# Full CIN and top-MLP kernel in raw Bass: embedding gathers, two interaction layers pipelined across five engines, and a three-layer tower, with hand-placed semaphores

A Trainium2 kernel in raw Bass, reviewed for correctness before it was run.

## The reference

~~~python
import numpy as np
import jax
import jax.numpy as jnp
def _softmax(x, axis=-1):
    return jax.nn.softmax(x, axis=axis)
def _gelu(x):
    return jax.nn.gelu(x, approximate=True)
def _silu(x):
    return jax.nn.silu(x)
def _sigmoid(x):
    return jax.nn.sigmoid(x)
def _layernorm(x, axis=-1, eps=1e-05):
    m = jnp.mean(x, axis=axis, keepdims=True)
    v = jnp.var(x, axis=axis, keepdims=True)
    return (x - m) / jnp.sqrt(v + eps)
def _scatter_add(tgt, idx, src, axis=0):
    return tgt.at[idx].add(src)
def _segment_sum(src, seg, n):
    return jax.ops.segment_sum(src, seg, n)
kernel_name = 'mk_dlrm_tower_d1_rec_r8_0f9653'
def setup_inputs(seed: int=0):
    np.random.seed(seed)
    _w = jnp.asarray
    def _rec_inputs():
        import jax
        import jax.numpy as jnp
        _tk = jax.random.key(seed)
        dense_ctx = jax.random.normal(jax.random.fold_in(_tk, 190), (2048, 16), jnp.float32)
        ids = jnp.stack([jax.random.randint(jax.random.fold_in(_tk, 200 + f), (2048,), 0, v, jnp.int32) for f, v in enumerate([125000, 12500, 1000, 12500, 12500, 125000, 125000, 1250, 1000, 125000, 1250, 12500, 12500, 125000, 1000, 12500, 1000, 125000, 1250, 12500, 1250, 12500, 1000, 1250, 1000, 12500, 125000, 1250, 1000, 12500, 125000, 125000, 1000, 1250, 1250, 12500, 1000, 12500, 125000])], axis=1)
        tbl_0 = 0.05 * jax.random.normal(jax.random.fold_in(_tk, 500 + 0), (125000, 16), jnp.float32)
        tbl_1 = 0.05 * jax.random.normal(jax.random.fold_in(_tk, 500 + 1), (12500, 16), jnp.float32)
        tbl_2 = 0.05 * jax.random.normal(jax.random.fold_in(_tk, 500 + 2), (1000, 16), jnp.float32)
        tbl_3 = 0.05 * jax.random.normal(jax.random.fold_in(_tk, 500 + 3), (12500, 16), jnp.float32)
        tbl_4 = 0.05 * jax.random.normal(jax.random.fold_in(_tk, 500 + 4), (12500, 16), jnp.float32)
        tbl_5 = 0.05 * jax.random.normal(jax.random.fold_in(_tk, 500 + 5), (125000, 16), jnp.float32)
        tbl_6 = 0.05 * jax.random.normal(jax.random.fold_in(_tk, 500 + 6), (125000, 16), jnp.float32)
        tbl_7 = 0.05 * jax.random.normal(jax.random.fold_in(_tk, 500 + 7), (1250, 16), jnp.float32)
        tbl_8 = 0.05 * jax.random.normal(jax.random.fold_in(_tk, 500 + 8), (1000, 16), jnp.float32)
        tbl_9 = 0.05 * jax.random.normal(jax.random.fold_in(_tk, 500 + 9), (125000, 16), jnp.float32)
        tbl_10 = 0.05 * jax.random.normal(jax.random.fold_in(_tk, 500 + 10), (1250, 16), jnp.float32)
        tbl_11 = 0.05 * jax.random.normal(jax.random.fold_in(_tk, 500 + 11), (12500, 16), jnp.float32)
        tbl_12 = 0.05 * jax.random.normal(jax.random.fold_in(_tk, 500 + 12), (12500, 16), jnp.float32)
        tbl_13 = 0.05 * jax.random.normal(jax.random.fold_in(_tk, 500 + 13), (125000, 16), jnp.float32)
        tbl_14 = 0.05 * jax.random.normal(jax.random.fold_in(_tk, 500 + 14), (1000, 16), jnp.float32)
        tbl_15 = 0.05 * jax.random.normal(jax.random.fold_in(_tk, 500 + 15), (12500, 16), jnp.float32)
        tbl_16 = 0.05 * jax.random.normal(jax.random.fold_in(_tk, 500 + 16), (1000, 16), jnp.float32)
        tbl_17 = 0.05 * jax.random.normal(jax.random.fold_in(_tk, 500 + 17), (125000, 16), jnp.float32)
        tbl_18 = 0.05 * jax.random.normal(jax.random.fold_in(_tk, 500 + 18), (1250, 16), jnp.float32)
        tbl_19 = 0.05 * jax.random.normal(jax.random.fold_in(_tk, 500 + 19), (12500, 16), jnp.float32)
        tbl_20 = 0.05 * jax.random.normal(jax.random.fold_in(_tk, 500 + 20), (1250, 16), jnp.float32)
        tbl_21 = 0.05 * jax.random.normal(jax.random.fold_in(_tk, 500 + 21), (12500, 16), jnp.float32)
        tbl_22 = 0.05 * jax.random.normal(jax.random.fold_in(_tk, 500 + 22), (1000, 16), jnp.float32)
        tbl_23 = 0.05 * jax.random.normal(jax.random.fold_in(_tk, 500 + 23), (1250, 16), jnp.float32)
        tbl_24 = 0.05 * jax.random.normal(jax.random.fold_in(_tk, 500 + 24), (1000, 16), jnp.float32)
        tbl_25 = 0.05 * jax.random.normal(jax.random.fold_in(_tk, 500 + 25), (12500, 16), jnp.float32)
        tbl_26 = 0.05 * jax.random.normal(jax.random.fold_in(_tk, 500 + 26), (125000, 16), jnp.float32)
        tbl_27 = 0.05 * jax.random.normal(jax.random.fold_in(_tk, 500 + 27), (1250, 16), jnp.float32)
        tbl_28 = 0.05 * jax.random.normal(jax.random.fold_in(_tk, 500 + 28), (1000, 16), jnp.float32)
        tbl_29 = 0.05 * jax.random.normal(jax.random.fold_in(_tk, 500 + 29), (12500, 16), jnp.float32)
        tbl_30 = 0.05 * jax.random.normal(jax.random.fold_in(_tk, 500 + 30), (125000, 16), jnp.float32)
        tbl_31 = 0.05 * jax.random.normal(jax.random.fold_in(_tk, 500 + 31), (125000, 16), jnp.float32)
        tbl_32 = 0.05 * jax.random.normal(jax.random.fold_in(_tk, 500 + 32), (1000, 16), jnp.float32)
        tbl_33 = 0.05 * jax.random.normal(jax.random.fold_in(_tk, 500 + 33), (1250, 16), jnp.float32)
        tbl_34 = 0.05 * jax.random.normal(jax.random.fold_in(_tk, 500 + 34), (1250, 16), jnp.float32)
        tbl_35 = 0.05 * jax.random.normal(jax.random.fold_in(_tk, 500 + 35), (12500, 16), jnp.float32)
        tbl_36 = 0.05 * jax.random.normal(jax.random.fold_in(_tk, 500 + 36), (1000, 16), jnp.float32)
        tbl_37 = 0.05 * jax.random.normal(jax.random.fold_in(_tk, 500 + 37), (12500, 16), jnp.float32)
        tbl_38 = 0.05 * jax.random.normal(jax.random.fold_in(_tk, 500 + 38), (125000, 16), jnp.float32)
        _rk = jax.random.fold_in(_tk, 7)
        W_top1 = 0.0606339 * jax.random.normal(jax.random.fold_in(_tk, 801), (272, 512), jnp.float32)
        W_top2 = 0.0441942 * jax.random.normal(jax.random.fold_in(_tk, 802), (512, 256), jnp.float32)
        W_top3 = 0.0625 * jax.random.normal(jax.random.fold_in(_tk, 803), (256, 1), jnp.float32)
        b_top1 = jnp.zeros((512,), jnp.float32)
        b_top2 = jnp.zeros((256,), jnp.float32)
        return (dense_ctx, ids, tbl_0, tbl_1, tbl_2, tbl_3, tbl_4, tbl_5, tbl_6, tbl_7, tbl_8, tbl_9, tbl_10, tbl_11, tbl_12, tbl_13, tbl_14, tbl_15, tbl_16, tbl_17, tbl_18, tbl_19, tbl_20, tbl_21, tbl_22, tbl_23, tbl_24, tbl_25, tbl_26, tbl_27, tbl_28, tbl_29, tbl_30, tbl_31, tbl_32, tbl_33, tbl_34, tbl_35, tbl_36, tbl_37, tbl_38, W_top1, b_top1, W_top2, b_top2, W_top3)
    dense_ctx, ids, tbl_0, tbl_1, tbl_2, tbl_3, tbl_4, tbl_5, tbl_6, tbl_7, tbl_8, tbl_9, tbl_10, tbl_11, tbl_12, tbl_13, tbl_14, tbl_15, tbl_16, tbl_17, tbl_18, tbl_19, tbl_20, tbl_21, tbl_22, tbl_23, tbl_24, tbl_25, tbl_26, tbl_27, tbl_28, tbl_29, tbl_30, tbl_31, tbl_32, tbl_33, tbl_34, tbl_35, tbl_36, tbl_37, tbl_38, W_top1, b_top1, W_top2, b_top2, W_top3 = _rec_inputs()
    def _L0_rec_setup():
        import jax, jax.numpy as jnp
        import numpy as np
        B, M, D = (1024, 39, 16)
        S1, S2 = (128, 128)
        def _cin_layer(x0, xk, W, b):
            out = jnp.einsum('bhd,bmd,shm->bsd', xk, x0, W) + b[None, :, None]
            return jax.nn.relu(out)
        key = jax.random.key(seed)
        k0, k1, k2 = jax.random.split(key, 3)
        x0 = jax.random.normal(k0, (B, M, D), dtype=jnp.float32)
        W1 = jax.random.normal(k1, (S1, M, M), dtype=jnp.float32) * 0.05
        b1 = jnp.zeros((S1,), dtype=jnp.float32)
        W2 = jax.random.normal(k2, (S2, S1, M), dtype=jnp.float32) * 0.05
        b2 = jnp.zeros((S2,), dtype=jnp.float32)
        return {'x0': x0, 'W1': W1, 'b1': b1, 'W2': W2, 'b2': b2}
    _L0_rec_all = _L0_rec_setup()
    _L0_rec_in = {k: v for k, v in _L0_rec_all.items() if k in ('W1', 'b1', 'W2', 'b2')}
    del _L0_rec_all
    return {'dense_ctx': dense_ctx, 'ids': ids, 'tbl_0': tbl_0, 'tbl_1': tbl_1, 'tbl_2': tbl_2, 'tbl_3': tbl_3, 'tbl_4': tbl_4, 'tbl_5': tbl_5, 'tbl_6': tbl_6, 'tbl_7': tbl_7, 'tbl_8': tbl_8, 'tbl_9': tbl_9, 'tbl_10': tbl_10, 'tbl_11': tbl_11, 'tbl_12': tbl_12, 'tbl_13': tbl_13, 'tbl_14': tbl_14, 'tbl_15': tbl_15, 'tbl_16': tbl_16, 'tbl_17': tbl_17, 'tbl_18': tbl_18, 'tbl_19': tbl_19, 'tbl_20': tbl_20, 'tbl_21': tbl_21, 'tbl_22': tbl_22, 'tbl_23': tbl_23, 'tbl_24': tbl_24, 'tbl_25': tbl_25, 'tbl_26': tbl_26, 'tbl_27': tbl_27, 'tbl_28': tbl_28, 'tbl_29': tbl_29, 'tbl_30': tbl_30, 'tbl_31': tbl_31, 'tbl_32': tbl_32, 'tbl_33': tbl_33, 'tbl_34': tbl_34, 'tbl_35': tbl_35, 'tbl_36': tbl_36, 'tbl_37': tbl_37, 'tbl_38': tbl_38, 'W_top1': W_top1, 'b_top1': b_top1, 'W_top2': W_top2, 'b_top2': b_top2, 'W_top3': W_top3, 'L0_rec_W1': _L0_rec_in['W1'], 'L0_rec_b1': _L0_rec_in['b1'], 'L0_rec_W2': _L0_rec_in['W2'], 'L0_rec_b2': _L0_rec_in['b2']}
def reference(dense_ctx, ids, tbl_0, tbl_1, tbl_2, tbl_3, tbl_4, tbl_5, tbl_6, tbl_7, tbl_8, tbl_9, tbl_10, tbl_11, tbl_12, tbl_13, tbl_14, tbl_15, tbl_16, tbl_17, tbl_18, tbl_19, tbl_20, tbl_21, tbl_22, tbl_23, tbl_24, tbl_25, tbl_26, tbl_27, tbl_28, tbl_29, tbl_30, tbl_31, tbl_32, tbl_33, tbl_34, tbl_35, tbl_36, tbl_37, tbl_38, W_top1, b_top1, W_top2, b_top2, W_top3, L0_rec_W1, L0_rec_b1, L0_rec_W2, L0_rec_b2):
    import jax
    import jax.numpy as jnp
    def _L0_rec_ref(x0, W1, b1, W2, b2):
        import jax, jax.numpy as jnp
        import numpy as np
        B, M, D = (1024, 39, 16)
        S1, S2 = (128, 128)
        def _cin_layer(x0, xk, W, b):
            out = jnp.einsum('bhd,bmd,shm->bsd', xk, x0, W) + b[None, :, None]
            return jax.nn.relu(out)
        x1 = _cin_layer(x0, x0, W1, b1)
        x2 = _cin_layer(x0, x1, W2, b2)
        p1 = x1.sum(axis=-1)
        p2 = x2.sum(axis=-1)
        return jnp.concatenate([p1, p2], axis=-1)
    e = jnp.stack([tbl_0[ids[:, 0]], tbl_1[ids[:, 1]], tbl_2[ids[:, 2]], tbl_3[ids[:, 3]], tbl_4[ids[:, 4]], tbl_5[ids[:, 5]], tbl_6[ids[:, 6]], tbl_7[ids[:, 7]], tbl_8[ids[:, 8]], tbl_9[ids[:, 9]], tbl_10[ids[:, 10]], tbl_11[ids[:, 11]], tbl_12[ids[:, 12]], tbl_13[ids[:, 13]], tbl_14[ids[:, 14]], tbl_15[ids[:, 15]], tbl_16[ids[:, 16]], tbl_17[ids[:, 17]], tbl_18[ids[:, 18]], tbl_19[ids[:, 19]], tbl_20[ids[:, 20]], tbl_21[ids[:, 21]], tbl_22[ids[:, 22]], tbl_23[ids[:, 23]], tbl_24[ids[:, 24]], tbl_25[ids[:, 25]], tbl_26[ids[:, 26]], tbl_27[ids[:, 27]], tbl_28[ids[:, 28]], tbl_29[ids[:, 29]], tbl_30[ids[:, 30]], tbl_31[ids[:, 31]], tbl_32[ids[:, 32]], tbl_33[ids[:, 33]], tbl_34[ids[:, 34]], tbl_35[ids[:, 35]], tbl_36[ids[:, 36]], tbl_37[ids[:, 37]], tbl_38[ids[:, 38]]], axis=1)
    z = _L0_rec_ref(e, L0_rec_W1, L0_rec_b1, L0_rec_W2, L0_rec_b2)
    z = z.reshape(z.shape[0], -1)
    h = jnp.concatenate([z, dense_ctx], axis=1)
    h = jnp.maximum(h @ W_top1 + b_top1, 0.0)
    h = jnp.maximum(h @ W_top2 + b_top2, 0.0)
    y = h @ W_top3
    return y
_drawn_inputs = setup_inputs
def setup_inputs(seed=0):
    import zlib
    import numpy as np
    out = dict(_drawn_inputs(seed))
    spreads = {'b_top1': (0.0, 0.1),
     'b_top2': (0.0, 0.1),
     'L0_rec_b1': (0.0, 0.1),
     'L0_rec_b2': (0.0, 0.1)}
    factors = {'tbl_0': 4.692,
     'tbl_1': 4.412,
     'tbl_2': 7.655,
     'tbl_3': 6.196,
     'tbl_4': 6.465,
     'tbl_5': 7.359,
     'tbl_6': 5.559,
     'tbl_7': 4.538,
     'tbl_8': 8.0,
     'tbl_9': 7.156,
     'tbl_10': 6.356,
     'tbl_11': 5.758,
     'tbl_12': 5.396,
     'tbl_14': 8.0,
     'tbl_15': 6.365,
     'tbl_16': 7.344,
     'tbl_17': 4.612,
     'tbl_18': 5.422,
     'tbl_19': 4.478,
     'tbl_20': 8.0,
     'tbl_21': 3.338,
     'tbl_22': 8.0,
     'tbl_23': 7.276,
     'tbl_24': 7.732,
     'tbl_25': 4.987,
     'tbl_26': 4.492,
     'tbl_27': 6.732,
     'tbl_28': 7.922,
     'tbl_29': 5.234,
     'tbl_30': 5.102,
     'tbl_31': 3.06,
     'tbl_32': 7.974,
     'tbl_33': 7.562,
     'tbl_34': 7.195,
     'tbl_35': 7.044,
     'tbl_36': 8.0,
     'tbl_37': 8.0,
     'tbl_38': 6.19,
     'tbl_13': 4.033}
    for name, (base, spread) in spreads.items():
        noise = np.random.default_rng([zlib.crc32(name.encode()), seed]).standard_normal(out[name].shape)
        drawn = base * np.exp(spread * noise) if base else spread * noise
        out[name] = jnp.asarray(drawn.astype(out[name].dtype))
    for name, factor in factors.items():
        out[name] = (out[name] * factor).astype(out[name].dtype)
    return out
~~~

## The kernel

A first version; none has passed the check yet.

The kernel computes the whole tower for 2048 rows in 16 blocks of 128, two blocks per loop trip. The first interaction layer uses its symmetry: 20 cyclic shifts of the 39 fields replace the full 39×39 product. The second layer runs as hi/lo float32r matmuls into a five-bank PSUM ring that ScalarE and VectorE drain together, with GpSimd summing the leaves. Gathers, index loads and pooled outputs are overlapped with the main loop, and the dense tower runs at the end in four chunks of 512 rows.

~~~python
from contextlib import ExitStack
import concourse.bass as bass
from concourse import mybir
F32 = mybir.dt.float32
F32R = mybir.dt.float32r
I32 = mybir.dt.int32
ALU = mybir.AluOpType
ACT = mybir.ActivationFunctionType
AX = mybir.AxisListType
P = 128
M = 39
D = 16
S = 128
SHIFTS = (M + 1) // 2
PER = P // M
KT = -(-SHIFTS // PER)
KR = PER * M
WIDE = M + SHIFTS - 1
WINS = PER - 1 + SHIFTS
QUAD = 4
BANK = 4
NB = -(-M // BANK)
RING = 5
SLOTS = QUAD * NB
ACT_BLOCKS = [2] * (NB - 1) + [0]
BLOCKS = [min(BANK, M - BANK * n) for n in range(NB)]
DVE_BLOCKS = [b - a for b, a in zip(BLOCKS, ACT_BLOCKS)]
NA = sum(ACT_BLOCKS)
NF = sum(DVE_BLOCKS)
ACT_UPTO = [sum(ACT_BLOCKS[:n + 1]) for n in range(NB)]
DVE_UPTO = [sum(DVE_BLOCKS[:n + 1]) for n in range(NB)]
LEAVES = NA + 1
ADDS = 5
SETS = 4
LAG = 2
PAIR = 2 * D
QUADS = PAIR // QUAD
PAIRB = PAIR * NB
EARLY = 9
GATHERS = [(M - 15) * d // EARLY for d in range(EARLY + 1)] + [M - 15 + 15 * (d - EARLY) // (D - EARLY) for d in range(EARLY + 1, D + 1)]
def cin_kernel(nc, tables, ids, dense_t, w1a, w1b, b1, w2, b2, wt1, bt1, wt2, bt2, wt3, out):
    B = ids.shape[0]
    NBLK = B // P
    ITERS = NBLK // 2
    DN = dense_t.shape[0]
    N1 = wt1.shape[1] // P
    N2 = wt2.shape[1] // P
    CH = 512
    NCH = B // CH
    with ExitStack() as ctx:
        def sb(name, shape, dt=F32):
            return ctx.enter_context(nc.sbuf_tensor(name, shape, dt))
        def sem(name):
            return ctx.enter_context(nc.semaphore(name))
        w2h = sb("w2h", [P, M * S], F32R)
        w2l = sb("w2l", [P, M * S], F32R)
        leaves = sb("leaves", [P, SETS, LEAVES, S])
        leaves_flat = leaves[:].rearrange("p a b c -> p (a b c)")
        w2f = leaves_flat[:, 0:M * S]
        w1c = sb("w1c", [P, KT, S])
        w1t = sb("w1t", [P, KT, S])
        ident = sb("ident", [P, P])
        b1c = sb("b1c", [P, 1])
        b2r = sb("b2r", [P, S])
        idx = sb("idx", [P, 2, M], I32)
        emb = sb("emb", [P, 2, M * D])
        x0 = sb("x0", [P, 2, D, WIDE])
        win = sb("win", [P, QUAD, WINS * M])
        fac = sb("fac", [P, 2, QUAD * P])
        pair = sb("pair", [P, KT, QUAD * P])
        x1f = sb("x1f", [P, 2, QUAD * P])
        x1h = sb("x1h", [P, 2, QUAD * P], F32R)
        x1l = sb("x1l", [P, 2, QUAD * P], F32R)
        z1q = sb("z1q", [P, 2, QUAD, P])
        z2p = sb("z2p", [P, 2, S])
        z1 = sb("z1", [P, NBLK, P])
        z2 = sb("z2", [P, NBLK, S])
        wt1s = sb("wt1s", [P, 3, N1 * P])
        wt2s = sb("wt2s", [P, N1, N2 * P])
        wt3s = sb("wt3s", [P, N2])
        bt1s = sb("bt1s", [P, N1])
        bt2s = sb("bt2s", [P, N2])
        dts = sb("dts", [DN, B])
        yrow = pair[0:1, :, :].rearrange("p a b -> p (a b)")[:, 0:B]
        z2t = leaves_flat[:, 0:2 * CH].rearrange("p (a c) -> p a c", a=2)
        h1 = leaves_flat[:, 2 * CH:(2 + 2 * N1) * CH].rearrange("p (a m c) -> p a m c", a=2, m=N1)
        h2 = leaves_flat[:, (2 + 2 * N1) * CH:(2 + 2 * N1 + 2 * N2) * CH].rearrange("p (a m c) -> p a m c", a=2, m=N2)
        ps = ctx.enter_context(nc.psum_tensor("ps", [P, 8, 512], F32))
        TR, X1 = RING, RING + 2
        consts = sem("consts")
        w2_in = sem("w2_in")
        set_up = sem("set_up")
        w1_zero = sem("w1_zero")
        w1_sum = sem("w1_sum")
        w2_high = sem("w2_high")
        w2_low = sem("w2_low")
        idx_in = [sem("idx_in0"), sem("idx_in1")]
        gathered = [sem("gathered0"), sem("gathered1")]
        x0_set = sem("x0_set")
        win_set = sem("win_set")
        turned = sem("turned")
        fac_set = sem("fac_set")
        pair_set = sem("pair_set")
        x1_sum = sem("x1_sum")
        x1_set = sem("x1_set")
        high_set = sem("high_set")
        low_set = sem("low_set")
        z1q_set = sem("z1q_set")
        z1_set = sem("z1_set")
        bank_full = sem("bank_full")
        fma = sem("fma")
        scaled = sem("scaled")
        tree = sem("tree")
        x2_set = sem("x2_set")
        z1_out = [sem("z1_out0"), sem("z1_out1")]
        z2_out = [sem("z2_out0"), sem("z2_out1")]
        m_turn = sem("m_turn")
        m_z2t = sem("m_z2t")
        m_h1 = sem("m_h1")
        m_r1 = sem("m_r1")
        m_h2 = sem("m_h2")
        m_r2 = sem("m_r2")
        m_y = sem("m_y")
        m_yc = sem("m_yc")
        y_out = sem("y_out")
        z1h = sem("z1h")
        NCONST = 11
        block = ctx.enter_context(nc.Block())
        def wait(eng, s, it, per, k):
            v = it * per + k
            if isinstance(v, int) and v <= 0:
                return
            eng.wait_ge(s, v)
        def iterations(eng, body):
            body(0, True, False)
            with eng.Fori(1, ITERS - 1) as it:
                body(it, False, False)
            body(ITERS - 1, False, True)
        @block.sync
        def _(sp):
            for u in range(2):
                sp.dma_start(idx[:, u, :], ids[u * P:(u + 1) * P, :]).then_inc(idx_in[u], 16)
            sp.dma_start(w1c[0:KR, :, :], w1a).then_inc(consts, 16)
            sp.wait_ge(w1_zero, 1)
            sp.dma_start(w1t[M:KR, 0, :], w1b[M:KR, 0, :]).then_inc(consts, 16)
            sp.dma_start(w1t[0:KR, 1:KT, :], w1b[:, 1:KT, :]).then_inc(consts, 16)
            sp.dma_start(b1c[:, :], b1.rearrange("(p a) -> p a", a=1)).then_inc(consts, 16)
            sp.dma_start(w2f, w2).then_inc(w2_in, 16)
            sp.dma_start(b2r[:, :], b2.rearrange("(a s) -> a s", a=1).broadcast_to([P, S])).then_inc(consts, 16)
            sp.dma_start(wt1s[:, 0:2, :], wt1[0:2 * P, :].rearrange("(k p) n -> p k n", p=P)).then_inc(consts, 16)
            sp.dma_start(wt1s[0:DN, 2, :], wt1[2 * P:2 * P + DN, :]).then_inc(consts, 16)
            sp.dma_start(wt2s[:, :, :], wt2.rearrange("(k p) n -> p k n", p=P)).then_inc(consts, 16)
            sp.dma_start(wt3s[:, :], wt3).then_inc(consts, 16)
            sp.dma_start(bt1s[:, :], bt1).then_inc(consts, 16)
            sp.dma_start(bt2s[:, :], bt2).then_inc(consts, 16)
            sp.dma_start(dts[:, :], dense_t).then_inc(consts, 16)
            def body(it, first, last):
                for u in range(2):
                    if not last:
                        wait(sp, gathered[u], it, 16 * M, 16 * M)
                        sp.dma_start(idx[:, u, :], ids[bass.ds((it * 2 + u + 2) * P, P), :]).then_inc(idx_in[u], 16)
                    wait(sp, z1_set, it, 2, u + 1)
                    sp.dma_start(z1[:, bass.ds(it * 2 + u, 1), :], z1q[:, u, 0:1, :]).then_inc(z1_out[u], 16)
                    wait(sp, x2_set, it, PAIR, (u + 1) * D)
                    sp.dma_start(z2[:, bass.ds(it * 2 + u, 1), :], z2p[:, u:u + 1, :]).then_inc(z2_out[u], 16)
            iterations(sp, body)
            sp.wait_ge(m_yc, NCH)
            sp.dma_start(out.rearrange("b a -> a b"), yrow[:, :]).then_inc(y_out, 16)
            sp.wait_ge(y_out, 16)
        @block.gpsimd
        def _(pool):
            pool.memset(ident[:, :], 0.0).then_inc(set_up, 1)
            pool.wait_ge(set_up, 1)
            pool.affine_select(out=ident[:, :], in_=ident[:, :], compare_op=ALU.not_equal, fill=1.0, base=0,
                               pattern=[[-1, P]], channel_multiplier=1).then_inc(set_up, 1)
            def gather(u, f0, f1):
                for f in range(f0, f1):
                    pool.indirect_dma_start(
                        out=emb[:, u, f * D:(f + 1) * D], out_offset=None, in_=tables[f],
                        in_offset=bass.IndirectOffsetOnAxis(ap=idx[:, u, f:f + 1], axis=0)).then_inc(gathered[u], 16)
            def body(it, first, last):
                for t in range(PAIR):
                    u, d = divmod(t, D)
                    ahead = 1 if d < EARLY else 2
                    blk = u + ahead
                    if not (last and blk > 1):
                        v = blk % 2
                        if d == EARLY:
                            wait(pool, idx_in[v], it, 16, 16 * (blk // 2 + 1))
                            wait(pool, x0_set, it, 2, blk - 1)
                        gather(v, GATHERS[d] - (M - 15 if ahead == 2 else -15), GATHERS[d + 1] - (M - 15 if ahead == 2 else -15))
                    if d == D - 2:
                        wait(pool, z1q_set, it, QUADS, (u + 1) * 4)
                        wait(pool, z1_set, it, 2, u)
                        pool.tensor_tensor(z1q[:, u, 0:2, :], z1q[:, u, 0:2, :], z1q[:, u, 2:4, :], ALU.add).then_inc(z1h, 1)
                        wait(pool, z1h, it, 2, u + 1)
                        pool.tensor_tensor(z1q[:, u, 0, :], z1q[:, u, 0, :], z1q[:, u, 1, :], ALU.add).then_inc(z1_set, 1)
                    r = t % SETS
                    wait(pool, scaled, it, PAIR * NA, (t + 1) * NA)
                    wait(pool, fma, it, PAIR * NF, (t + 1) * NF)
                    steps = [(leaves[:, r, 0:9, :], leaves[:, r, 9:18, :]),
                             (leaves[:, r, 0:4, :], leaves[:, r, 4:8, :]),
                             (leaves[:, r, 0:2, :], leaves[:, r, 2:4, :]),
                             (leaves[:, r, 0:2, :], leaves[:, r, 8:19:10, :]),
                             (leaves[:, r, 0, :], leaves[:, r, 1, :])]
                    for k, (a, b) in enumerate(steps):
                        if k:
                            wait(pool, tree, it, PAIR * ADDS, t * ADDS + k)
                        pool.tensor_tensor(a, a, b, ALU.add).then_inc(tree, 1)
            pool.wait_ge(idx_in[0], 16)
            gather(0, 0, M)
            pool.wait_ge(idx_in[1], 16)
            gather(1, 0, 15)
            iterations(pool, body)
        @block.scalar
        def _(act):
            def arrange(it, u, blk):
                wait(act, gathered[u], it, 16 * M, 16 * M * (blk // 2 + 1))
                wait(act, fma, it, PAIR * NF, (blk - 1) * D * NF)
                src = emb[:, u, :].rearrange("p (f d) -> p d f", d=D)
                act.copy(x0[:, u, :, 0:M], src)
                act.copy(x0[:, u, :, M:WIDE], src[:, :, 0:WIDE - M]).then_inc(x0_set, 1)
            def windows(it, q, i):
                blk, quad = divmod(q, 4)
                if i == 0:
                    wait(act, x0_set, it, 2, blk + 1)
                    wait(act, turned, it, QUADS * (KT + 1), q * (KT + 1))
                x = x0[:, blk % 2, quad * QUAD + i, 0:1]
                row = [list(e) for e in x.ap][0]
                src = [bass.AP(tensor=x.tensor, offset=x.offset, ap=[row, [step, n], [1, M]])
                       for step, n in ((0, PER - 1), (1, SHIFTS))]
                act.copy(win[:, i, 0:(PER - 1) * M].rearrange("p (k i) -> p k i", i=M), src[0]).then_inc(win_set, 1)
                act.copy(win[:, i, (PER - 1) * M:].rearrange("p (k i) -> p k i", i=M), src[1]).then_inc(win_set, 1)
            def factor(it, q):
                wait(act, turned, it, QUADS * (KT + 1), q * (KT + 1) + 1)
                wait(act, pair_set, it, QUADS * KT, (q - 1) * KT)
                act.copy(fac[0:KR, q % 2, :], ps[0:KR, TR, :]).then_inc(fac_set, 1)
            def relu_x1(it, q):
                wait(act, x1_sum, it, QUADS, q + 1)
                wait(act, z1q_set, it, QUADS, q - 1)
                act.activation(x1f[:, q % 2, :], ps[:, X1, :], ACT.Relu, bias=b1c[:, :]).then_inc(x1_set, 1)
                wait(act, x1_set, it, QUADS, q + 1)
                wait(act, bank_full, it, PAIRB, (q - 1) * SLOTS)
                act.copy(x1h[:, q % 2, :], x1f[:, q % 2, :]).then_inc(high_set, 1)
            def body(it, first, last):
                for t in range(PAIR):
                    u, d = divmod(t, D)
                    r = t % SETS
                    wait(act, x2_set, it, PAIR, t - SETS + 1)
                    for n in range(NB):
                        if ACT_BLOCKS[n]:
                            wait(act, bank_full, it, PAIRB, t * NB + n + 1)
                        for k in range(ACT_BLOCKS[n]):
                            a = (ACT_UPTO[n - 1] if n else 0) + k
                            m = n * BANK + k
                            slot = LEAVES - 1 if a == 0 else a - 1
                            act.activation(leaves[:, r, slot, :], ps[:, n % RING, k * S:(k + 1) * S], ACT.Copy,
                                           scale=x0[:, u, d, m:m + 1]).then_inc(scaled, 1)
                        s = (t % QUAD) * NB + n
                        q = t // QUAD + 1
                        if d == EARLY and n == 5 and not (last and u == 1):
                            arrange(it, (u + 1) % 2, u + 1)
                        if s in range(26, 38, 3) and not (last and q + 1 >= QUADS):
                            windows(it, q + 1, (s - 26) // 3)
                        if last and q == QUADS:
                            continue
                        if s == 2:
                            factor(it, q)
                        if s == 30:
                            relu_x1(it, q)
            act.wait_ge(w2_in, 16)
            act.copy(w2h[:, :], w2f).then_inc(w2_high, 1)
            arrange(0, 0, 0)
            act.wait_ge(consts, 16 * NCONST)
            for i in range(QUAD):
                windows(0, 0, i)
            factor(0, 0)
            for i in range(QUAD):
                windows(0, 1, i)
            relu_x1(0, 0)
            act.wait_ge(w2_low, 1)
            iterations(act, body)
            def relu_h2(n):
                for m in range(N2):
                    act.wait_ge(m_h2, n * N2 + m + 1)
                    if n >= 2:
                        act.wait_ge(m_y, n - 1)
                    act.activation(h2[:, n % 2, m, :], ps[:, TR + m, :], ACT.Relu, bias=bt2s[:, m:m + 1]).then_inc(m_r2, 1)
            for n in range(NCH):
                for m in range(N1):
                    act.wait_ge(m_h1, n * N1 + m + 1)
                    if n >= 2:
                        act.wait_ge(m_h2, (n - 1) * N2)
                    act.activation(h1[:, n % 2, m, :], ps[:, m, :], ACT.Relu, bias=bt1s[:, m:m + 1]).then_inc(m_r1, 1)
                if n:
                    relu_h2(n - 1)
            relu_h2(NCH - 1)
        @block.vector
        def _(dve):
            def multiply(it, q, t):
                rows = KR if t < KT - 1 else (SHIFTS - PER * (KT - 1)) * M
                wait(dve, turned, it, QUADS * (KT + 1), q * (KT + 1) + t + 2)
                if t == 0:
                    wait(dve, fac_set, it, QUADS, q + 1)
                    wait(dve, x1_sum, it, QUADS, q)
                dve.tensor_tensor(pair[0:rows, t, :], ps[0:rows, TR + (t + 1) % 2, :], fac[0:rows, q % 2, :],
                                  ALU.mult).then_inc(pair_set, 1)
            def split_x1(it, q):
                blk, quad = divmod(q, 4)
                wait(dve, high_set, it, QUADS, q + 1)
                wait(dve, bank_full, it, PAIRB, (q - 1) * SLOTS)
                dve.tensor_tensor(x1l[:, q % 2, :], x1f[:, q % 2, :], x1h[:, q % 2, :].bitcast(F32),
                                  ALU.subtract).then_inc(low_set, 1)
                if quad == 0:
                    wait(dve, z1_out[blk % 2], it, 16, 16 * (blk // 2))
                dve.tensor_reduce(z1q[:, blk % 2, quad, :], x1f[:, q % 2, :].rearrange("p (d b) -> p b d", d=QUAD),
                                  AX.X, ALU.add).then_inc(z1q_set, 1)
            def finish(it, t):
                blk, d = divmod(t, D)
                wait(dve, tree, it, PAIR * ADDS, (t + 1) * ADDS)
                total, acc = leaves[:, t % SETS, 0, :], z2p[:, blk % 2, :]
                if d == 0:
                    wait(dve, z2_out[blk % 2], it, 16, 16 * (blk // 2))
                    dve.tensor_scalar(acc, total, 0.0, None, ALU.max).then_inc(x2_set, 1)
                else:
                    wait(dve, x2_set, it, PAIR, t)
                    dve.scalar_tensor_tensor(out=acc, in0=total, scalar=0.0, in1=acc, op0=ALU.max,
                                             op1=ALU.add).then_inc(x2_set, 1)
            def body(it, first, last):
                for t in range(PAIR):
                    u, d = divmod(t, D)
                    r = t % SETS
                    for n in range(NB):
                        wait(dve, bank_full, it, PAIRB, t * NB + n + 1)
                        for k in range(DVE_BLOCKS[n]):
                            f = (DVE_UPTO[n - 1] if n else 0) + k
                            at = ACT_BLOCKS[n] + k
                            m = n * BANK + at
                            own = leaves[:, r, LEAVES - 2 + f % 2, :]
                            start = own
                            if f == 0:
                                start = b2r[:, :]
                            elif f == 1:
                                wait(dve, scaled, it, PAIR * NA, t * NA + 1)
                            else:
                                wait(dve, fma, it, PAIR * NF, t * NF + f - 1)
                            dve.scalar_tensor_tensor(out=own, in0=ps[:, n % RING, at * S:(at + 1) * S],
                                                     scalar=x0[:, u, d, m:m + 1], in1=start,
                                                     op0=ALU.mult, op1=ALU.add).then_inc(fma, 1)
                        s = (t % QUAD) * NB + n
                        q = t // QUAD + 1
                        if n == 5 and not (first and t < LAG):
                            finish(it, t - LAG)
                        if last and q == QUADS:
                            continue
                        if s in range(5, 5 + 3 * KT, 3):
                            multiply(it, q, (s - 5) // 3)
                        if s == 31:
                            split_x1(it, q)
                if last:
                    for t in range(PAIR - LAG, PAIR):
                        finish(it, t)
            dve.memset(w1t[0:KR, 0, :], 0.0).then_inc(w1_zero, 1)
            dve.wait_ge(consts, 16 * NCONST)
            dve.tensor_tensor(w1c[0:KR, :, :], w1c[0:KR, :, :], w1t[0:KR, :, :], ALU.add).then_inc(w1_sum, 1)
            dve.wait_ge(w2_high, 1)
            dve.tensor_tensor(w2l[:, :], w2f, w2h[:, :].bitcast(F32), ALU.subtract).then_inc(w2_low, 1)
            dve.wait_ge(w2_low, 1)
            dve.wait_ge(x0_set, 1)
            for t in range(KT):
                multiply(0, 0, t)
            split_x1(0, 0)
            iterations(dve, body)
            def copy_y(n):
                dve.wait_ge(m_y, n + 1)
                dve.tensor_copy(yrow[0:1, n * CH:(n + 1) * CH], ps[0:1, X1, :]).then_inc(m_yc, 1)
            dve.wait_ge(z2_out[0], 16 * ITERS)
            dve.wait_ge(z2_out[1], 16 * ITERS)
            for n in range(NCH):
                dve.wait_ge(m_turn, n + 1)
                if n >= 2:
                    dve.wait_ge(m_h1, (n - 1) * N1)
                dve.tensor_copy(z2t[:, n % 2, :], ps[:, 4, :]).then_inc(m_z2t, 1)
                if n:
                    copy_y(n - 1)
            copy_y(NCH - 1)
        @block.tensor
        def _(pe):
            def turn(it, q, g):
                if g == 0:
                    wait(pe, win_set, it, QUADS * QUAD * 2, (q + 1) * QUAD * 2)
                if g < 2:
                    wait(pe, pair_set, it, QUADS * KT, (q - 1) * KT + KT - 1 + g)
                elif g == 2:
                    wait(pe, fac_set, it, QUADS, q + 1)
                else:
                    wait(pe, pair_set, it, QUADS * KT, q * KT + g - 2)
                first = 0 if g == 0 else PER * g - 1
                n = min(PER, WINS - first)
                for i in range(QUAD):
                    mm = pe.transpose(ps[0:n * M, TR + g % 2, i * P:(i + 1) * P], win[:, i, first * M:(first + n) * M],
                                      ident[:, :])
                mm.then_inc(turned, 1)
            def contract(it, q, t):
                rows = KR if t < KT - 1 else (SHIFTS - PER * (KT - 1)) * M
                wait(pe, pair_set, it, QUADS * KT, q * KT + t + 1)
                if t == 0:
                    wait(pe, x1_set, it, QUADS, q)
                mm = pe.matmul(ps[:, X1, :], w1c[0:rows, t, :], pair[0:rows, t, :], start=(t == 0), stop=(t == KT - 1))
                if t == KT - 1:
                    mm.then_inc(x1_sum, 1)
            def body(it, first, last):
                for t in range(PAIR):
                    for n in range(NB):
                        s = (t % QUAD) * NB + n
                        q = t // QUAD + 1
                        if not (last and q == QUADS):
                            if s in range(1, 1 + 3 * (KT + 1), 3):
                                turn(it, q, (s - 1) // 3)
                            if s in range(10, 10 + 3 * KT, 3):
                                contract(it, q, (s - 10) // 3)
                        if s == 0:
                            wait(pe, low_set, it, QUADS, q)
                            wait(pe, high_set, it, QUADS, q)
                        g = t * NB + n - RING
                        tt, nn = divmod(g, NB)
                        wait(pe, fma, it, PAIR * NF, tt * NF + DVE_UPTO[nn])
                        wait(pe, scaled, it, PAIR * NA, tt * NA + ACT_UPTO[nn])
                        par, at = (t // QUAD) % 2, (t % QUAD) * P
                        hi, lo = x1h[:, par, at:at + P], x1l[:, par, at:at + P]
                        w = slice(n * BANK * S, (n * BANK + BLOCKS[n]) * S)
                        dst = ps[:, n % RING, 0:BLOCKS[n] * S]
                        pe.matmul(dst, hi, w2h[:, w], start=True, stop=False)
                        pe.matmul(dst, hi, w2l[:, w], start=False, stop=False)
                        pe.matmul(dst, lo, w2h[:, w], start=False, stop=True).then_inc(bank_full, 1)
            pe.wait_ge(set_up, 2)
            pe.wait_ge(w1_sum, 1)
            for g in range(KT + 1):
                turn(0, 0, g)
            for t in range(KT):
                contract(0, 0, t)
            pe.wait_ge(w2_low, 1)
            iterations(pe, body)
            pe.wait_ge(x2_set, NBLK * D)
            for u in range(2):
                pe.wait_ge(z1_out[u], 16 * ITERS)
                pe.wait_ge(z2_out[u], 16 * ITERS)
            def upper(n):
                pe.wait_ge(m_r1, (n + 1) * N1)
                for m in range(N2):
                    if n:
                        pe.wait_ge(m_r2, (n - 1) * N2 + m + 1)
                    for k in range(N1):
                        mm = pe.matmul(ps[:, TR + m, :], wt2s[:, k, m * P:(m + 1) * P], h1[:, n % 2, k, :],
                                       start=(k == 0), stop=(k == N1 - 1))
                    mm.then_inc(m_h2, 1)
                pe.wait_ge(m_r2, (n + 1) * N2)
                if n:
                    pe.wait_ge(m_yc, n)
                for k in range(N2):
                    mm = pe.matmul(ps[0:1, X1, :], wt3s[:, k:k + 1], h2[:, n % 2, k, :], start=(k == 0), stop=(k == N2 - 1))
                mm.then_inc(m_y, 1)
            for n in range(NCH):
                if n:
                    pe.wait_ge(m_z2t, n)
                for i in range(CH // P):
                    mm = pe.transpose(ps[:, 4, i * P:(i + 1) * P], z2[:, n * (CH // P) + i, :], ident[:, :])
                mm.then_inc(m_turn, 1)
                pe.wait_ge(m_z2t, n + 1)
                zin = [(wt1s[:, 0, :], z1[:, n * (CH // P):(n + 1) * (CH // P), :]),
                       (wt1s[:, 1, :], z2t[:, n % 2, :]),
                       (wt1s[0:DN, 2, :], dts[:, n * CH:(n + 1) * CH])]
                for m in range(N1):
                    if n:
                        pe.wait_ge(m_r1, (n - 1) * N1 + m + 1)
                    for k, (w, x) in enumerate(zin):
                        mm = pe.matmul(ps[:, m, :], w[:, m * P:(m + 1) * P], x, start=(k == 0), stop=(k == 2))
                    mm.then_inc(m_h1, 1)
                if n:
                    upper(n - 1)
            upper(NCH - 1)
def kernel(**inputs):
    import numpy as np
    import concourse.bacc as bacc
    from concourse.bass_utils import run_bass_kernel_spmd
    a = {k: np.asarray(v) for k, v in inputs.items()}
    i = np.tile(np.arange(M), PER)[:, None]
    k = (np.arange(KR) // M)[:, None] + PER * np.arange(KT)[None, :]
    j = (i + k) % M
    i = np.broadcast_to(i, j.shape)
    w1 = a["L0_rec_W1"].transpose(1, 2, 0)
    arrays = {f"tbl_{f}": a[f"tbl_{f}"] for f in range(M)}
    arrays |= {
        "ids": a["ids"], "dense_t": a["dense_ctx"].T, "w1a": w1[i, j], "w1b": w1[j, i], "b1": a["L0_rec_b1"],
        "w2": a["L0_rec_W2"].transpose(1, 2, 0).reshape(S, M * S), "b2": a["L0_rec_b2"],
        "wt1": a["W_top1"], "bt1": a["b_top1"].reshape(-1, P).T, "wt2": a["W_top2"],
        "bt2": a["b_top2"].reshape(-1, P).T, "wt3": a["W_top3"].reshape(-1, P).T,
    }
    arrays = {n: np.ascontiguousarray(x) for n, x in arrays.items()}
    nc = bacc.Bacc("TRN2", target_bir_lowering=False, num_devices=1)
    ap = {n: nc.dram_tensor(n, x.shape, mybir.dt.from_np(x.dtype), kind="ExternalInput").ap() for n, x in arrays.items()}
    out = nc.dram_tensor("y", (a["ids"].shape[0], 1), F32, kind="ExternalOutput").ap()
    tables = [ap[f"tbl_{f}"] for f in range(M)]
    cin_kernel(nc, tables, *(ap[n] for n in ("ids", "dense_t", "w1a", "w1b", "b1", "w2", "b2", "wt1", "bt1", "wt2",
                                             "bt2", "wt3")), out)
    r = run_bass_kernel_spmd(nc, [arrays], core_ids=[0])
    return r.results[0]["y"]
~~~

## The check

The check is the build for the chip, then a run in the instruction-level simulator with its race detector on. The run must end, and the outputs must be finite and agree with the reference within bounds. The ways it can end:

A. it passes
B. a data race: two accesses to the same memory (SBUF, PSUM or DRAM) that nothing orders, a PSUM bank conflict among them
C. a semaphore race: a wait that different increments can meet, or an increment or clear that is not ordered with a wait and can change what the wait sees
D. deadlock or hang: instructions wait on each other for ever, whether the build finds the cycle, the simulator stops, or the run times out
E. NaN or inf turns up in an output or on the way
F. wrong values: finite, but they differ from the reference by more than the check allows
G. a read of memory that was never written or still holds another tile's data, or an access out of bounds
H. the build refuses the kernel: no space, an operand or instruction that the hardware rules do not allow, or a check of the builder such as low-precision accumulation
I. the chip stops the program with an error

## The review, before the run

Constants used below: KT=7, KR=117, NB=10, RING=5, NA=18, NF=21, PAIR=32, QUADS=8, NBLK=16, ITERS=8.

**Setup loads (least trust).** `NCONST = 11`, and both ScalarE and VectorE wait `consts` at `16 * NCONST` = 176. The DMAs ending in `.then_inc(consts, 16)` are:
- `w1c`, `w1t[M:KR, 0]`, `w1t[0:KR, 1:KT]`, `b1c`, `b2r`
- `wt1s[:, 0:2]`, `wt1s[0:DN, 2]`, `wt2s`, `wt3s`, `bt1s`, `bt2s`, `dts`

That is twelve, a total of 192; `w2f` has its own semaphore. Eleven of the twelve meet the wait, and so do partial counts from all twelve.

The Trainium skill's DMA page says completion is not FIFO per issuing engine, and that a shared semaphore proves landing only at its full count. So 176 does not say that `w1c`, `w1t`, `b1c` or `b2r` is in SBUF. TensorE, which reads `dts`, never waits on `consts` itself: its `w1_sum` follows the same short wait. In practice `dts` probably lands long before use, so values may be right, but the wait is ambiguous. Every other DMA semaphore is raised by a single DMA or split by parity, and waited at its full count.

**Ring banks.** TensorE reuses bank `n % RING` after `fma` and `scaled` reach the counts of step g−5, so write against read is ordered. ScalarE reads columns 0–255 and VectorE 256–511 of the same bank after the same `bank_full`, with no order between them. The skill's PSUM page counts two reads by different engines as a collision. This is the second doubt; it depends on whether the detector flags two reads.

**Turn banks.** g=2 waits `fac_set`. g≥3 waits `pair_set` at q·7+g−2, the multiply that drained the bank two turns earlier. g=0 and g=1 wait for the previous quad's sixth and seventh multiplies. Safe.

**pair, fac, x1.** `multiply` at t=0 waits `x1_sum` ≥ q. `factor` waits for quad q−2's multiplies. `x1h` and `x1l` wait `bank_full` ≥ (q−1)·40, and `x1f` waits `z1q_set` ≥ q−1. Safe.

**leaves.** ScalarE waits `x2_set` ≥ t−3, so the set's last user (t−4) is finished. VectorE ran that finish itself. The chains in slots 17 and 18 wait `fma` at f−1. The tree folds slots 0–17, then 8 and 18: all 19 once. The `w2f` alias is released by `w2_low`.

**Gathers.** Each block gets fields 0–14 during d≥9 two blocks ahead and 15–38 during d<9 one block ahead: 39 in all, matching 16·39. Reuse of `emb` is held by `x0_set`, and reuse of `idx` by `gathered`.

**z1, z2.** Parity semaphores and waits at 16·(block//2) protect both accumulators. `x2_set` totals 30+6·32+32+2 = 256.

**Deadlock.** Turn g runs at s=1+3g, multiply t at 5+3t, contract t at 10+3t, relu at 30 and split at 31. Each consumer sits after its producer and within the ring's reach. The arrange at d=9 needs gathers issued by d=8. No cycle.

**Algebra and shapes.** Shifts 0–19 over 39 fields cover each unordered pair once, and `w1t[0:M, 0]` stays zero so the diagonal is not doubled. Window reads end at 19+38=57 < 58. The last tile uses 78 rows in `multiply`, `turn` and `contract`.

**Space.** SBUF is about 184 KB per partition, PSUM is all eight banks, and there are 41 semaphores.

**Numerics.** The three hi/lo products keep near-fp32 accuracy. All F32R operands are written as F32R.

**Tower.** `z2t`, `h1`, `h2` and `yrow` alias buffers that are finished once `x2_set` reaches 256. Their double-buffer waits count correctly.

Chances: A 13%, B 21%, C 54%, D 3%, E 1%, F 2%, G 2%, H 3%, I 1%.

Forecast: C

## The result

The version failed with a semaphore race.

~~~text
SemaphoreRace: DVE (I-6349) waits for semaphore $100 consts >= 176, which can be met by SP (I-54) (incremented it to 16), SP (I-56) (incremented it to 32), SP (I-57) (incremented it to 48), SP (I-58) (incremented it to 64), SP (I-60) (incremented it to 80), SP (I-61) (incremented it to 96), SP (I-62) (incremented it to 112), SP (I-63) (incremented it to 128), SP (I-64) (incremented it to 144), SP (I-65) (incremented it to 160), SP (I-66) (incremented it to 176) and also by SP (I-56) (incremented it to 32), SP (I-57) (incremented it to 48), SP (I-58) (incremented it to 64), SP (I-60) (incremented it to 80), SP (I-61) (incremented it to 96), SP (I-62) (incremented it to 112), SP (I-63) (incremented it to 128), SP (I-64) (incremented it to 144), SP (I-65) (incremented it to 160), SP (I-66) (incremented it to 176), SP (I-67) (incremented it to 192): on hardware the wait may pass after either.
~~~

## The repair

A later version passed the same check. Against the failing version:

~~~diff
--- before.py
+++ after.py
@@ -22,9 +22,10 @@
 NB = -(-M // BANK)
 RING = 5
 SLOTS = QUAD * NB
-ACT_BLOCKS = [2] * (NB - 1) + [0]
+ACT_BANKS = (0, 3, 5, 7)
 BLOCKS = [min(BANK, M - BANK * n) for n in range(NB)]
-DVE_BLOCKS = [b - a for b, a in zip(BLOCKS, ACT_BLOCKS)]
+ACT_BLOCKS = [BLOCKS[n] if n in ACT_BANKS else 0 for n in range(NB)]
+DVE_BLOCKS = [0 if n in ACT_BANKS else BLOCKS[n] for n in range(NB)]
 NA = sum(ACT_BLOCKS)
 NF = sum(DVE_BLOCKS)
 ACT_UPTO = [sum(ACT_BLOCKS[:n + 1]) for n in range(NB)]
@@ -87,7 +88,9 @@
         h2 = leaves_flat[:, (2 + 2 * N1) * CH:(2 + 2 * N1 + 2 * N2) * CH].rearrange("p (a m c) -> p a m c", a=2, m=N2)
         ps = ctx.enter_context(nc.psum_tensor("ps", [P, 8, 512], F32))
         TR, X1 = RING, RING + 2
-        consts = sem("consts")
+        w1_in = sem("w1_in")
+        b_in = sem("b_in")
+        mlp_in = sem("mlp_in")
         w2_in = sem("w2_in")
         set_up = sem("set_up")
         w1_zero = sem("w1_zero")
@@ -124,7 +127,7 @@
         m_yc = sem("m_yc")
         y_out = sem("y_out")
         z1h = sem("z1h")
-        NCONST = 11
+        MLP_LOADS = 7
         block = ctx.enter_context(nc.Block())
         def wait(eng, s, it, per, k):
             v = it * per + k
@@ -140,29 +143,25 @@
         def _(sp):
             for u in range(2):
                 sp.dma_start(idx[:, u, :], ids[u * P:(u + 1) * P, :]).then_inc(idx_in[u], 16)
-            sp.dma_start(w1c[0:KR, :, :], w1a).then_inc(consts, 16)
+            sp.dma_start(w1c[0:KR, :, :], w1a).then_inc(w1_in, 16)
             sp.wait_ge(w1_zero, 1)
-            sp.dma_start(w1t[M:KR, 0, :], w1b[M:KR, 0, :]).then_inc(consts, 16)
-            sp.dma_start(w1t[0:KR, 1:KT, :], w1b[:, 1:KT, :]).then_inc(consts, 16)
-            sp.dma_start(b1c[:, :], b1.rearrange("(p a) -> p a", a=1)).then_inc(consts, 16)
+            sp.dma_start(w1t[M:KR, 0, :], w1b[M:KR, 0, :]).then_inc(w1_in, 16)
+            sp.dma_start(w1t[0:KR, 1:KT, :], w1b[:, 1:KT, :]).then_inc(w1_in, 16)
+            sp.dma_start(b1c[:, :], b1.rearrange("(p a) -> p a", a=1)).then_inc(b_in, 16)
             sp.dma_start(w2f, w2).then_inc(w2_in, 16)
-            sp.dma_start(b2r[:, :], b2.rearrange("(a s) -> a s", a=1).broadcast_to([P, S])).then_inc(consts, 16)
-            sp.dma_start(wt1s[:, 0:2, :], wt1[0:2 * P, :].rearrange("(k p) n -> p k n", p=P)).then_inc(consts, 16)
-            sp.dma_start(wt1s[0:DN, 2, :], wt1[2 * P:2 * P + DN, :]).then_inc(consts, 16)
-            sp.dma_start(wt2s[:, :, :], wt2.rearrange("(k p) n -> p k n", p=P)).then_inc(consts, 16)
-            sp.dma_start(wt3s[:, :], wt3).then_inc(consts, 16)
-            sp.dma_start(bt1s[:, :], bt1).then_inc(consts, 16)
-            sp.dma_start(bt2s[:, :], bt2).then_inc(consts, 16)
-            sp.dma_start(dts[:, :], dense_t).then_inc(consts, 16)
+            sp.dma_start(b2r[:, :], b2.rearrange("(a s) -> a s", a=1).broadcast_to([P, S])).then_inc(b_in, 16)
+            sp.dma_start(wt1s[:, 0:2, :], wt1[0:2 * P, :].rearrange("(k p) n -> p k n", p=P)).then_inc(mlp_in, 16)
+            sp.dma_start(wt1s[0:DN, 2, :], wt1[2 * P:2 * P + DN, :]).then_inc(mlp_in, 16)
+            sp.dma_start(wt2s[:, :, :], wt2.rearrange("(k p) n -> p k n", p=P)).then_inc(mlp_in, 16)
+            sp.dma_start(wt3s[:, :], wt3).then_inc(mlp_in, 16)
+            sp.dma_start(bt1s[:, :], bt1).then_inc(mlp_in, 16)
+            sp.dma_start(bt2s[:, :], bt2).then_inc(mlp_in, 16)
+            sp.dma_start(dts[:, :], dense_t).then_inc(mlp_in, 16)
             def body(it, first, last):
                 for u in range(2):
                     if not last:
                         wait(sp, gathered[u], it, 16 * M, 16 * M)
                         sp.dma_start(idx[:, u, :], ids[bass.ds((it * 2 + u + 2) * P, P), :]).then_inc(idx_in[u], 16)
-                    wait(sp, z1_set, it, 2, u + 1)
-                    sp.dma_start(z1[:, bass.ds(it * 2 + u, 1), :], z1q[:, u, 0:1, :]).then_inc(z1_out[u], 16)
-                    wait(sp, x2_set, it, PAIR, (u + 1) * D)
-                    sp.dma_start(z2[:, bass.ds(it * 2 + u, 1), :], z2p[:, u:u + 1, :]).then_inc(z2_out[u], 16)
             iterations(sp, body)
             sp.wait_ge(m_yc, NCH)
             sp.dma_start(out.rearrange("b a -> a b"), yrow[:, :]).then_inc(y_out, 16)
@@ -183,12 +182,11 @@
                     u, d = divmod(t, D)
                     ahead = 1 if d < EARLY else 2
                     blk = u + ahead
+                    v = blk % 2
                     if not (last and blk > 1):
-                        v = blk % 2
                         if d == EARLY:
                             wait(pool, idx_in[v], it, 16, 16 * (blk // 2 + 1))
                             wait(pool, x0_set, it, 2, blk - 1)
-                        gather(v, GATHERS[d] - (M - 15 if ahead == 2 else -15), GATHERS[d + 1] - (M - 15 if ahead == 2 else -15))
                     if d == D - 2:
                         wait(pool, z1q_set, it, QUADS, (u + 1) * 4)
                         wait(pool, z1_set, it, 2, u)
@@ -198,15 +196,18 @@
                     r = t % SETS
                     wait(pool, scaled, it, PAIR * NA, (t + 1) * NA)
                     wait(pool, fma, it, PAIR * NF, (t + 1) * NF)
-                    steps = [(leaves[:, r, 0:9, :], leaves[:, r, 9:18, :]),
+                    steps = [(leaves[:, r, 0:8, :], leaves[:, r, 8:16, :]),
                              (leaves[:, r, 0:4, :], leaves[:, r, 4:8, :]),
                              (leaves[:, r, 0:2, :], leaves[:, r, 2:4, :]),
-                             (leaves[:, r, 0:2, :], leaves[:, r, 8:19:10, :]),
-                             (leaves[:, r, 0, :], leaves[:, r, 1, :])]
+                             (leaves[:, r, 0, :], leaves[:, r, 1, :]),
+                             (leaves[:, r, 0, :], leaves[:, r, 16, :])]
                     for k, (a, b) in enumerate(steps):
                         if k:
                             wait(pool, tree, it, PAIR * ADDS, t * ADDS + k)
                         pool.tensor_tensor(a, a, b, ALU.add).then_inc(tree, 1)
+                    if not (last and blk > 1):
+                        done = M - 15 if ahead == 2 else -15
+                        gather(v, GATHERS[d] - done, GATHERS[d + 1] - done)
             pool.wait_ge(idx_in[0], 16)
             gather(0, 0, M)
             pool.wait_ge(idx_in[1], 16)
@@ -242,10 +243,18 @@
                 wait(act, x1_set, it, QUADS, q + 1)
                 wait(act, bank_full, it, PAIRB, (q - 1) * SLOTS)
                 act.copy(x1h[:, q % 2, :], x1f[:, q % 2, :]).then_inc(high_set, 1)
+            def keep_sums(it, blk):
+                u = blk % 2
+                wait(act, z1_set, it, 2, blk + 1)
+                act.dma_start(z1[:, bass.ds(it * 2 + blk, 1), :], z1q[:, u, 0:1, :]).then_inc(z1_out[u], 16)
+                wait(act, x2_set, it, PAIR, (blk + 1) * D)
+                act.dma_start(z2[:, bass.ds(it * 2 + blk, 1), :], z2p[:, u:u + 1, :]).then_inc(z2_out[u], 16)
             def body(it, first, last):
                 for t in range(PAIR):
                     u, d = divmod(t, D)
                     r = t % SETS
+                    if d == 3 and not (first and u == 0):
+                        keep_sums(it, u - 1)
                     wait(act, x2_set, it, PAIR, t - SETS + 1)
                     for n in range(NB):
                         if ACT_BLOCKS[n]:
@@ -271,7 +280,7 @@
             act.wait_ge(w2_in, 16)
             act.copy(w2h[:, :], w2f).then_inc(w2_high, 1)
             arrange(0, 0, 0)
-            act.wait_ge(consts, 16 * NCONST)
+            act.wait_ge(b_in, 32)
             for i in range(QUAD):
                 windows(0, 0, i)
             factor(0, 0)
@@ -280,6 +289,7 @@
             relu_x1(0, 0)
             act.wait_ge(w2_low, 1)
             iterations(act, body)
+            keep_sums(ITERS - 1, 1)
             def relu_h2(n):
                 for m in range(N2):
                     act.wait_ge(m_h2, n * N2 + m + 1)
@@ -331,11 +341,11 @@
                     u, d = divmod(t, D)
                     r = t % SETS
                     for n in range(NB):
-                        wait(dve, bank_full, it, PAIRB, t * NB + n + 1)
+                        if DVE_BLOCKS[n]:
+                            wait(dve, bank_full, it, PAIRB, t * NB + n + 1)
                         for k in range(DVE_BLOCKS[n]):
                             f = (DVE_UPTO[n - 1] if n else 0) + k
-                            at = ACT_BLOCKS[n] + k
-                            m = n * BANK + at
+                            m = n * BANK + k
                             own = leaves[:, r, LEAVES - 2 + f % 2, :]
                             start = own
                             if f == 0:
@@ -344,7 +354,7 @@
                                 wait(dve, scaled, it, PAIR * NA, t * NA + 1)
                             else:
                                 wait(dve, fma, it, PAIR * NF, t * NF + f - 1)
-                            dve.scalar_tensor_tensor(out=own, in0=ps[:, n % RING, at * S:(at + 1) * S],
+                            dve.scalar_tensor_tensor(out=own, in0=ps[:, n % RING, k * S:(k + 1) * S],
                                                      scalar=x0[:, u, d, m:m + 1], in1=start,
                                                      op0=ALU.mult, op1=ALU.add).then_inc(fma, 1)
                         s = (t % QUAD) * NB + n
@@ -361,12 +371,11 @@
                     for t in range(PAIR - LAG, PAIR):
                         finish(it, t)
             dve.memset(w1t[0:KR, 0, :], 0.0).then_inc(w1_zero, 1)
-            dve.wait_ge(consts, 16 * NCONST)
+            dve.wait_ge(w1_in, 48)
             dve.tensor_tensor(w1c[0:KR, :, :], w1c[0:KR, :, :], w1t[0:KR, :, :], ALU.add).then_inc(w1_sum, 1)
             dve.wait_ge(w2_high, 1)
             dve.tensor_tensor(w2l[:, :], w2f, w2h[:, :].bitcast(F32), ALU.subtract).then_inc(w2_low, 1)
-            dve.wait_ge(w2_low, 1)
-            dve.wait_ge(x0_set, 1)
+            dve.wait_ge(b_in, 32)
             for t in range(KT):
                 multiply(0, 0, t)
             split_x1(0, 0)
@@ -424,8 +433,10 @@
                             wait(pe, high_set, it, QUADS, q)
                         g = t * NB + n - RING
                         tt, nn = divmod(g, NB)
-                        wait(pe, fma, it, PAIR * NF, tt * NF + DVE_UPTO[nn])
-                        wait(pe, scaled, it, PAIR * NA, tt * NA + ACT_UPTO[nn])
+                        if nn in ACT_BANKS:
+                            wait(pe, scaled, it, PAIR * NA, tt * NA + ACT_UPTO[nn])
+                        else:
+                            wait(pe, fma, it, PAIR * NF, tt * NF + DVE_UPTO[nn])
                         par, at = (t // QUAD) % 2, (t % QUAD) * P
                         hi, lo = x1h[:, par, at:at + P], x1l[:, par, at:at + P]
                         w = slice(n * BANK * S, (n * BANK + BLOCKS[n]) * S)
@@ -442,6 +453,7 @@
             pe.wait_ge(w2_low, 1)
             iterations(pe, body)
             pe.wait_ge(x2_set, NBLK * D)
+            pe.wait_ge(mlp_in, 16 * MLP_LOADS)
             for u in range(2):
                 pe.wait_ge(z1_out[u], 16 * ITERS)
                 pe.wait_ge(z2_out[u], 16 * ITERS)
~~~

## Which parts matter

Each of these was run through the same check:

- only the part of the repair at lines 191 to 210 (from `gather(v, GATHERS[d] - (M - 15 if ahead == 2 else -15), GATHERS[d + 1]`) of the failing version: failed with a semaphore race, as before
- the repair without its part at lines 191 to 210 (from `gather(v, GATHERS[d] - (M - 15 if ahead == 2 else -15), GATHERS[d + 1]`) of the failing version: was refused by the build ("IndexError: slice (Some(9), Some(18), None) for dimension 2 is out of range [0, 17] for [128, 4, 17, 128] /   line 169, in cin_kernel: @block.gpsimd /   line 213, in _: iterations(pool, body)")
- the repair without its part at lines 283 to 347 (from `def relu_h2(n):`) of the failing version: deadlocked ("DeadlockException: Deadlock detected! / simulate(): machine quiescent with 15 timeline(s) still parked — deadlock: /   core 0 I-106: parked on SemWait { wait: SyncWait { sync_type: semaphore, id: 140, ant_name: Some("m_yc"), wait_mode: sem_ge_imm, wait_value: Some(4), wait_reg: None }, receive_overhead_ns: 0 }")

## Why

**The fault.** Twelve loads on the SyncE queue end in `.then_inc(consts, 16)`: `w1c`, two into `w1t`, `b1c`, `b2r`, two into `wt1s`, then `wt2s`, `wt3s`, `bt1s`, `bt2s` and `dts`. The full count is 12 · 16 = 192. `NCONST = 11` makes VectorE and ScalarE wait at `16 * NCONST` = 176, one load short.

**The message.** The tool lists two sets of eleven increments that each reach 176.
- The first set runs from I-54 to I-66 and leaves out I-67, which took the count to 192. That is the last load, `dts`.
- The second set runs from I-56 to I-67 and leaves out I-54, which took the count to 16. That is the first load, `w1c`.

In the second case VectorE passes its wait and runs `dve.tensor_tensor(w1c[0:KR, :, :], w1c[0:KR, :, :], w1t[0:KR, :, :], ALU.add)` while `w1c` is still in flight. ScalarE's `act.wait_ge(consts, 16 * NCONST)` has the same defect; the message names only VectorE.

**What removes it.** The repair splits `consts` into three semaphores and waits for each at its full count:
- `w1_in`: three loads, `dve.wait_ge(w1_in, 48)`, before the `w1c` add.
- `b_in`: two loads, waited at 32 by ScalarE (`b1c`) and VectorE (`b2r`).
- `mlp_in`: seven loads, `pe.wait_ge(mlp_in, 16 * MLP_LOADS)` = 112, before the tower.

Each wait can now be met only when all its loads have landed, so this is a cure and does not just silence the check. The TensorE wait also covers `dts`. These lines were never run alone. That they are the cure rests on the message, the code and the pass of the whole repair.

**What the partial runs show.** The part at lines 191 to 210 moves the gathers after the tree and changes the tree's slices. Alone it leaves the semaphore race in place, so it is not the cure. The rest without it is refused because `ACT_BANKS` gives NA = 16 and `LEAVES` = 17, while the old slice `9:18` needs 18 slots. Those slices accompany the new bank split.

The part at lines 283 to 347 contains `keep_sums(ITERS - 1, 1)`, which stands after `iterations(act, body)` on ScalarE. With the `z1` and `z2` copies moved to ScalarE, the loop bodies copy the even blocks eight times and the odd blocks seven times. The last odd copy is that line.

Without it `z1_out[1]` stops at 7 · 16 = 112. TensorE's `pe.wait_ge(z1_out[u], 16 * ITERS)` needs 128 and stands before all tower work. TensorE therefore waits for a ScalarE copy that is never issued, no `m_y` follows, VectorE's `copy_y` never raises `m_yc`, and SyncE parks on `m_yc` at 4, as printed. The tool names only that last waiter; the rest is counted from the code. The line is needed by the move and not by the race.

**Not settled.** `ACT_BANKS` gives each filled bank to one reader, where the failing version let ScalarE and VectorE read the same bank with almost no order between them (in bank 0, VectorE's second and later reads follow ScalarE's first). Whether the check would have objected to that after the race is not shown. Nor does any run show that moving the copies or the gathers was needed. Setting `NCONST` to 12 is the smallest repair of the reported race (not run).

## On a chip

Yes, it can do harm: the Trainium skill's page "DMA: Bandwidth & Descriptors" says loads sharing a semaphore complete in no fixed order, only the full count proves that all data landed, and a short wait of this kind was seen to let stale data through on trn2. Here VectorE could build the first-layer weights from a `w1c` not yet landed. How often that would happen is not shown.

## The review in hindsight

The review's forecast was right. The deciding step was to list every DMA ending in `.then_inc(consts, 16)` and set the sum beside the wait: "That is twelve, a total of 192" against 176. It then noted that any eleven of the twelve meet the wait and that `w1c` may be among the missing, which is what the tool's second set shows.

It also separated a wait that is ambiguous from values that would come out wrong, which kept C ahead of F. It traced `dts` to TensorE, which never waits on `consts` itself; the repair adds a wait there.

Its second doubt, two engines reading one bank, falls under B, which was given 21% in all. The repair changes that code, but no run shows the check objecting to it, so the doubt stays open.

## What to carry to other kernels

For every semaphore raised by several DMAs, count the `then_inc` lines and compare the total with each wait. A wait below the full total of loads that may all be in flight can be met by different subsets, and it proves nothing about any single load. Group the loads that are needed at one point on one semaphore, and check that each wait on it asks for their full count. When copies move to another engine and lag by a block, count the increments of each parity, because a wait that counts a missing last copy never passes.
